# A change to a kernel

A Trainium2 kernel in raw Bass. Each change is traced through the code before it is run; then its result is given, and at the end why.

## The inputs

From the reference program:

~~~python
kernel_name = 'mk_xattn_seq_d1_seqx_r8_172d52'
_drawn_inputs = setup_inputs
def setup_inputs(seed: int=0):
    np.random.seed(seed)
    _w = jnp.asarray
    def _rec_inputs():
        import jax
        import jax.numpy as jnp
        _rk = jax.random.key(seed)
        x = 7.22e-05 + 1 * jax.random.normal(jax.random.fold_in(_rk, 1), (8, 100, 128), jnp.float32)
        _lenS = 100 - jax.random.randint(jax.random.fold_in(_rk, 7), (8,), 0, max(1, 100 // 4) + 1, jnp.int32)
        _lenS2 = 1444 - jax.random.randint(jax.random.fold_in(_rk, 8), (8,), 0, max(1, 1444 // 4) + 1, jnp.int32)
        _ctx_1024P = jax.random.normal(jax.random.fold_in(_rk, 11), (8, 16, 128), jnp.float32)
        _ctx_1024c = jax.random.dirichlet(jax.random.fold_in(_rk, 511), 0.3 * jnp.ones((16,), jnp.float32), (8, 1444))
        _ctx_1024t = jnp.einsum('bsk,bkd->bsd', _ctx_1024c, _ctx_1024P)
        _ctx_1024t = _ctx_1024t * jax.lax.rsqrt(jnp.mean(jnp.square(_ctx_1024t)) + 1e-12) * 0.953939
        ctx_1024 = 4.13588e-05 + 0.999923 * (_ctx_1024t + 0.3 * jax.random.normal(jax.random.fold_in(_rk, 611), (8, 1444, 128), jnp.float32))
        return (x, ctx_1024)
    x, ctx_1024 = _rec_inputs()
    def _L0_xattn_setup():
        import jax, jax.numpy as jnp
        import numpy as np
        N_HEAD, M_DIM, K_DIM, V_DIM = (16, 128, 64, 64)
        LN_EPS = 1e-05
        key = jax.random.key(seed)
        ks = jax.random.split(key, 10)
        B, L = (4, 256)
        q = jax.random.normal(ks[0], (B, L, M_DIM), dtype=jnp.float32)
        k = jax.random.normal(ks[1], (B, L, M_DIM), dtype=jnp.float32)
        v = jax.random.normal(ks[2], (B, L, M_DIM), dtype=jnp.float32)
        s = 1.0 / np.sqrt(M_DIM)
        W_qs = jax.random.normal(ks[3], (M_DIM, N_HEAD * K_DIM), dtype=jnp.float32) * s
        W_ks = jax.random.normal(ks[4], (M_DIM, N_HEAD * K_DIM), dtype=jnp.float32) * s
        W_vs = jax.random.normal(ks[5], (M_DIM, N_HEAD * V_DIM), dtype=jnp.float32) * s
        fc_w = jax.random.normal(ks[6], (N_HEAD * V_DIM, M_DIM), dtype=jnp.float32) * (1.0 / np.sqrt(N_HEAD * V_DIM))
        fc_b = jnp.zeros((M_DIM,), dtype=jnp.float32)
        ln_g = jnp.ones((M_DIM,), dtype=jnp.float32)
        ln_b = jnp.zeros((M_DIM,), dtype=jnp.float32)
        return {'q': q, 'k': k, 'v': v, 'W_qs': W_qs, 'W_ks': W_ks, 'W_vs': W_vs, 'fc_w': fc_w, 'fc_b': fc_b, 'ln_g': ln_g, 'ln_b': ln_b}
    _L0_xattn_all = _L0_xattn_setup()
    _L0_xattn_in = {k: v for k, v in _L0_xattn_all.items() if k in ('W_qs', 'W_ks', 'W_vs', 'fc_w', 'fc_b', 'ln_g', 'ln_b')}
    del _L0_xattn_all
    return {'x': x, 'ctx_1024': ctx_1024, 'L0_xattn_W_qs': _L0_xattn_in['W_qs'], 'L0_xattn_W_ks': _L0_xattn_in['W_ks'], 'L0_xattn_W_vs': _L0_xattn_in['W_vs'], 'L0_xattn_fc_w': _L0_xattn_in['fc_w'], 'L0_xattn_fc_b': _L0_xattn_in['fc_b'], 'L0_xattn_ln_g': _L0_xattn_in['ln_g'], 'L0_xattn_ln_b': _L0_xattn_in['ln_b']}
def setup_inputs(seed=0):
    import zlib
    import numpy as np
    out = dict(_drawn_inputs(seed))
    spreads = {'L0_xattn_fc_b': (0.0, 0.1), 'L0_xattn_ln_g': (1.0, 0.2), 'L0_xattn_ln_b': (0.0, 0.1)}
    factors = {}
    for name, (base, spread) in spreads.items():
        noise = np.random.default_rng([zlib.crc32(name.encode()), seed]).standard_normal(out[name].shape)
        drawn = base * np.exp(spread * noise) if base else spread * noise
        out[name] = jnp.asarray(drawn.astype(out[name].dtype))
    for name, factor in factors.items():
        out[name] = (out[name] * factor).astype(out[name].dtype)
    return out
~~~

## The kernel

This version passes the check below. Parts that the changes do not touch are left out, as marked.

~~~python
from contextlib import ExitStack
import concourse.bass as bass
from concourse import mybir
F32 = mybir.dt.float32
F32R = mybir.dt.float32r
U16 = mybir.dt.uint16
ALU = mybir.AluOpType
ACT = mybir.ActivationFunctionType
AX = mybir.AxisListType
P = 128
HEADS = 16
WARM_UP, KEEP_WARM = 8, 3
KD = 64
TEMPERATURE = float(KD) ** 0.5
LN_EPS = 1e-5
SLOTS = 12
CHUNKS = 3
CS = SLOTS // CHUNKS
QG = 4
RING = 5
TBANKS = 2
GROUPS = [range(0, 3), range(3, 6), range(6, 9), range(9, 13)]
# ... lines 23 to 35 stand in the diff
BEFORE = {1: [0], 2: [1], 3: [2], LOOP: [3, LOOP], LAST: [LOOP]}
NEXT_CTX = {6: [("ctxT", 0)], 8: [("ctxT", 1)], 10: [("ctxT", 2)]}
SIDES = [{t: NEXT_CTX.get(t, []) + ([("proj", 0)] if kind and t == PROJ_STEP else []) for t in range(13)}
         for kind in range(LAST)] + [{PROJ_STEP: [("proj", 0)]}]
for kind, t, e in ((0, 3, ("M", 1)), (0, 3, ("M", 2)), (0, 4, ("M", 3)), (1, 3, ("X", 1))):
    SIDES[kind][t].append(e)
Q_STEPS = [(0, t) for t in range(5, 13) for _ in range(2 - len(NEXT_CTX.get(t, [])))] + [(1, t) for t in range(3)]
Q_STEPS += [(1, t) for t in (5, 7, 9)] + [(2, t) for t in (0, 1, 2, 3, 5, 7, 9)] + [(3, t) for t in (0, 1, 2, 3, 5, 7)]
for n, (kind, t) in enumerate(Q_STEPS):
    SIDES[kind][t].append(("Q", n))
def cross_attention(nc, x, ctx, w_q, w_k, w_v, fc_w, fc_b, ln_g, ln_b, out):
    B, Q, D = x.shape
    K = ctx.shape[1]
    V = fc_w.shape[1]
    ROWS = HEADS * Q
    TILES = -(-ROWS // P)
    PAIRS = HEADS * KD // P
    WHALF = HEADS * KD // 2
    FULL = SLOTS - 1
    REST = K - P * FULL
    STACK = 3 * REST
    LOW = slice(64, 64 + REST)
    assert [b for some in SETS for b in some] == list(range(1, B)) and len(Q_STEPS) == len(SETS) * HEADS
    assert D == P and V == P and Q <= P and TILES == GROUPS[-1].stop
    assert 32 < REST and STACK <= P and LOW.stop <= STACK and LOW.start % 32 == 0
    def full_slots(c):
        return range(CS * c, min(CS * c + CS, FULL))
    def keys_of(s):
        return slice(P * s, P * s + P) if s < FULL else slice(P * FULL, K)
    WIDTH = [512, 512, K - 1024]
    START = [0, 512, 1024]
    assert CS * P == 512 and 0 < WIDTH[-1] <= 512
    def rows(t):
        return min(P, ROWS - P * t)
    def group_of(t):
        return next(g for g in range(NG) if t in GROUPS[g])
    def group_rows(g):
        return sum(rows(t) for t in GROUPS[g])
    def ready_heads(g):
        return P * GROUPS[g].start // Q
    NC = CHUNKS * TILES
    assert rows(TILES - 1) == FOLD and FOLD_SLOTS == 2 * CHUNKS and FOLD_WIDTH >= P + REST
    def folded(t):
        return t == TILES - 1
    def folded_keys(h, c):
        start = min(P * (FOLD_SLOTS * h + 2 * c), K - FOLD_WIDTH)
        return slice(start, start + FOLD_WIDTH)
# ... lines 83 to 99 left out
        before = by_dma(kind).index(t)
# ... lines 101 to 157 left out
    with ExitStack() as stack:
# ... lines 159 to 176 left out
        turned_halves = [sb(f"turned{i}", [P, 2 * PS, P], U16) for i in range(TURNED_BUFS)]
        joined = [sb(f"joined{i}", [P, PS, P]) for i in range(PARTS)]
# ... lines 179 to 217 left out
        q_store_hi = nc.dram_tensor("q_store_hi", [B - 1, P, ROWS], F32, kind="Internal").ap()
        q_store_lo = nc.dram_tensor("q_store_lo", [B - 1, P, ROWS], F32, kind="Internal").ap()
        recip_line = nc.dram_tensor("recip_line", [NG, P * len(GROUPS[-1])], F32, kind="Internal").ap()
        ring = [stack.enter_context(nc.psum_tensor(f"ring{i}", [P, 512], F32)) for i in range(RING)]
        tbank = [stack.enter_context(nc.psum_tensor(f"tbank{i}", [P, CS, P], F32)) for i in range(TBANKS)]
        pv = stack.enter_context(nc.psum_tensor("pv", [P, 512], F32))
        banks = ring + [pv] + [bank[:, :, :].rearrange("p s r -> p (s r)") for bank in tbank]
        ident_zeroed, ident_ready = sem("ident_zeroed"), sem("ident_ready")
        filler_set = sem("filler_set")
        cut_filled, cut_ready = sem("cut_filled"), sem("cut_ready")
        rest_hi_done, rest_cut_done, ctx_rest_done = sem("rest_hi_done"), sem("rest_cut_done"), sem("ctx_rest_done")
        x_first_loaded, x_loaded, wv_loaded = sem("x_first_loaded"), sem("x_loaded"), sem("wv_loaded")
        wq_loaded = [sem(f"wq_loaded{i}") for i in range(2)]
        wk_loaded = [sem(f"wk_loaded{i}") for i in range(2)]
        fc_loaded, rows_loaded, ctx_loaded = sem("fc_loaded"), sem("rows_loaded"), sem("ctx_loaded")
        zeros_set = sem("zeros_set")
        start_filled = sem("start_filled")
        start_copied, start_copied_act = sem("start_copied"), sem("start_copied_act")
        x_res_ready = sem("x_res_ready")
        scores_ready = sem("scores_ready")
        chunk_max = sem("chunk_max")
        max_ready = sem("max_ready")
        fold_max_ready, fold_swapped = sem("fold_max_ready"), sem("fold_swapped")
        fold_sum_moved, fold_sum_ready = sem("fold_sum_moved"), sem("fold_sum_ready")
        exp_done = sem("exp_done")
        wt_ready = sem("wt_ready")
        wt_hi_done = sem("wt_hi_done")
        wt_lo_done = sem("wt_lo_done")
        halved, joined_done = sem("halved"), sem("joined_done")
        turned_done = [sem(f"turned_done{i}") for i in range(PARTS)]
        dma_hi_done, dma_late_hi_done = sem("dma_hi_done"), sem("dma_late_hi_done")
        dma_lo_done, dma_rest_done = sem("dma_lo_done"), sem("dma_rest_done")
        pv_done = sem("pv_done")
        total_ready = sem("total_ready")
        recip_ready = sem("recip_ready")
        recip_stored = sem("recip_stored")
        rows_spread = sem("rows_spread")
        attended_done = sem("attended_done")
        q_ready, q_hi_done, q_lo_done = sem("q_ready"), sem("q_hi_done"), sem("q_lo_done")
        A_hi_done, A_lo_done = sem("A_hi_done"), sem("A_lo_done")
        xT_ready, xT_hi_done, xT_lo_done = sem("xT_ready"), sem("xT_hi_done"), sem("xT_lo_done")
        q_stored = [[sem(f"q_stored{i}_{j}") for j in range(STAGES[i])] for i in range(len(SETS))]
        q_loaded = [sem(f"q_loaded{i}") for i in range(QBLOCKS)]
        ctxT_ready, ctxT_hi_done, ctxT_lo_done = sem("ctxT_ready"), sem("ctxT_hi_done"), sem("ctxT_lo_done")
        ctx_hi_done, ctx_lo_done = sem("ctx_hi_done"), sem("ctx_lo_done")
        proj_ready = sem("proj_ready")
        y_ready, mean_ready = sem("y_ready"), sem("mean_ready")
        squares_ready, z_ready = sem("squares_ready"), sem("z_ready")
# ... lines 266 to 272 stand in the diff
            body(B - 1, LAST)
        def read_out(e, b):
            what, t, n = e
            if what == "s":
                return exp_done, b * NC + (CHUNKS * t + n + 1)
            if what == "Q":
                return q_lo_done, QBLOCKS + n + 1
            if what == "X":
                return xT_lo_done, n + 1
            if what == "M":
                return copied(("M", n))
            if what == "ctxT":
                return ctxT_lo_done, b * CHUNKS + (CHUNKS + n + 1)
            return y_ready, b
        def stage_of(n):
            i, h = set_of(n)
            w = Q * len(SETS[i])
            slot = h % STAGES[i]
            return [stage[:, (2 * slot + half) * w:(2 * slot + half + 1) * w] for half in range(2)]
        def stored_to(i, h):
            return [(q_stored[i][j], len(range(j, h + 1, STAGES[i])) * 32) for j in range(min(h + 1, STAGES[i]))]
        def copied(e):
            by_act = e in BY_ACT
            mine = [f for f in plain if (f in BY_ACT) == by_act]
            return (start_copied_act if by_act else start_copied), mine.index(e) + 1
        def start_read_out(e):
            if e[0] in ("s", "q", "ctxT", "X"):
                n = CHUNKS * e[1] + e[2] if e[0] == "s" else e[1]
                return {"s": exp_done, "q": q_lo_done, "ctxT": ctxT_lo_done, "X": xT_lo_done}[e[0]], n + 1
            return copied(e)
        def bank(e, kind):
            return banks[bank_of[kind][e]]
        def bank_free(e, b, kind):
            def last_in(kind, until=None):
                return [f for f in in_order[kind][:until] if bank_of[kind][f] == bank_of[kind][e]][-1:]
            here = in_order[kind].index(e)
            if kind == 0:
                return [start_read_out(f) if len(f) == 2 else read_out(f, b) for f in last_in(0, here)]
            if last_in(kind, here):
                return [read_out(f, b) for f in last_in(kind, here)]
            mine = bank_of[kind][e]
            ends = {[f for f in in_order[k] if bank_of[k][f] == mine][-1] for k in BEFORE[kind]}
            return [read_out(f, b - 1) for f in sorted(ends)]
        def heads_of(e):
            what, n = e
            if what == "A" and n < 4:
                return slice(4 * (n // 2) + n % 2, 4 * (n // 2) + n % 2 + 3, 2)
# ... lines 320 to 338 left out
        def _(sp):
# ... lines 340 to 357 left out
            def spread_reciprocals(b, g, first):
                n = len(GROUPS[g])
                sp.wait_ge(recip_stored, b * 16 * NG + 16 * (g + 1))
                if not (first and g == 0):
                    sp.wait_ge(attended_done, b * NG + g)
                sp.dma_start(recip_rows[:, 0:P * n], recip_line[g:g + 1, 0:P * n].broadcast_to([P, P * n]))\
                  .then_inc(rows_spread, 16)
            def store_queries(n):
                i, h = set_of(n)
                sp.wait_ge(q_lo_done, QBLOCKS + n + 1)
                for store, part in zip((q_store_hi, q_store_lo), stage_of(n)):
                    sp.dma_start(store[SETS[i].start - 1:SETS[i].stop - 1, :, Q * h:Q * h + Q].rearrange("b p q -> p b q"),
                                 part.rearrange("p (b q) -> p b q", q=Q).bitcast(F32))\
                      .then_inc(q_stored[i][h % STAGES[i]], 16)
            def load_queries(b, n, kind):
                if kind in (1, LOOP):
                    for stored in stored_to(0 if kind == 1 else 1, QG * n + QG - 1):
                        sp.wait_ge(*stored)
                sp.wait_ge(scores_ready, (b - 1) * NC + CHUNKS * (last_tile_of(n) + 1))
                for store, q in ((q_store_hi, q_hi), (q_store_lo, q_lo)):
                    for there, some in query_places(n):
                        part = slice(QB * n + some.start, QB * n + some.stop)
                        sp.dma_start(q[:, there].bitcast(F32), store[bass.ds(b - 1, 1), :, part].rearrange("b p q -> p (b q)"))\
                          .then_inc(q_loaded[n], 16)
            LOADS = {2: [(1, 0)], 5: [(1, 1)], 8: [(1, 2)], 11: [(1, 3)]}
            FIRST_LOADS = {9: [(1, 0)], 12: [(1, 1)]}
            SECOND_LOADS = {0: [(0, 2)], 4: [(0, 3)]}
            CTX_STEP = 3
            GROUP_STARTS = [group.start for group in GROUPS]
            def turn_part(n, p):
                sp.wait_ge(halved, n * PARTS + (p + 1))
                if n * PARTS + p >= TURNED_BUFS:
                    sp.wait_ge(joined_done, n * PARTS + p + 1 - TURNED_BUFS)
                sp.dma_start_transpose(turned_halves[(n * PARTS + p) % TURNED_BUFS][:, :, :], halves[p])\
                  .then_inc(turned_done[p], 16)
            def side_stores(kind, t):
                for what, n in sides(kind, t):
                    if what == "Q":
                        store_queries(n)
            def body(b, kind):
                for t in range(TILES):
                    g = group_of(t)
                    if t in by_dma(kind):
                        n = dma_tile(b, kind, t)
                        bb, gg = (b, g - 1) if g else (b - 1, NG - 1)
                        turn_part(n, 0)
                        turn_part(n, 1)
# ... lines 405 to 411 stand in the diff
                        sp.wait_ge(ctxT_ready, b * CHUNKS + CHUNKS)
                        load_full(sp, b + 1)
                        load_rest(sp, b + 1)
                    if t + 1 < TILES and t + 1 not in GROUP_STARTS:
                        side_stores(kind, t)
                    elif kind == LAST and t == TILES - 1:
                        side_stores(kind, t)
                        store_reciprocals(b, g)
                        spread_reciprocals(b, g, False)
                    loads = FIRST_LOADS.get(t, []) if kind == 0 else LOADS.get(t, []) if kind != LAST else []
                    if kind == 1:
                        loads = SECOND_LOADS.get(t, []) + loads
                    for ahead, n in loads:
                        load_queries(b + ahead, n, LOOP if kind in (3, LOOP) else kind + ahead)
            batches(body)
            sp.wait_ge(result_ready, B - 1)
            sp.dma_start(out[0:B - 1].rearrange("b q d -> q b d"), z[:, 0:B - 1, :]).then_inc(stored, 16)
            sp.wait_ge(result_ready, B)
            sp.dma_start(out[B - 1], z[:, B - 1, :]).then_inc(stored, 16)
            sp.wait_ge(stored, 32)
        @block.gpsimd
        def _(pool):
            pool.memset(ident[:, :], 0.0).then_inc(ident_zeroed, 1)
            pool.wait_ge(ident_zeroed, 1)
            pool.affine_select(out=ident[:, :], in_=ident[:, :], compare_op=ALU.not_equal, fill=1.0, base=0,
                               pattern=[[-1, P]], channel_multiplier=1).then_inc(ident_ready, 1)
            pool.memset(one[:, :, :], 1.0).then_inc(filler_set, 1)
            for part in (q_hi, q_lo):
                for zero in (ROWS - FOLD, ROWS + FOLD):
                    pool.memset(part[:, zero:zero + FOLD].bitcast(F32), 0.0).then_inc(filler_set, 1)
            for i in range(2):
                pool.memset(weights[:, i, P * FULL + STACK:P * SLOTS], 0.0).then_inc(filler_set, 1)
            pool.memset(cut[:, :], 1.0).then_inc(cut_filled, 1)
            pool.wait_ge(cut_filled, 1)
            for n, half in enumerate((0, LOW.start)):
                pool.affine_select(out=cut[half:half + 64, :], in_=cut[half:half + 64, :], compare_op=ALU.is_ge,
                                   fill=0.0, base=-REST, pattern=[[0, 1]], channel_multiplier=1).then_inc(cut_ready, 1)
                pool.wait_ge(cut_ready, n + 1)
            def stack_rest(b):
                rest = ctx_in[0:STACK, FULL, :]
                pool.tensor_tensor(rest_hi[0:STACK, :], rest, one[0:STACK, 0, :].broadcast_to([STACK, P]), ALU.mult)\
                    .then_inc(rest_hi_done, 1)
                pool.wait_ge(rest_hi_done, b + 1)
                pool.tensor_tensor(rest_cut[0:STACK, :], rest_hi[0:STACK, :].bitcast(F32),
                                   cut[0:STACK, :].broadcast_to([STACK, P]), ALU.mult).then_inc(rest_cut_done, 1)
                pool.wait_ge(rest_cut_done, b + 1)
                pool.tensor_tensor(ctx_rest[0:STACK, :], rest, rest_cut[0:STACK, :], ALU.subtract)\
                    .then_inc(ctx_rest_done, 1)
            def context_halves(b, c, first):
# ... lines 461 to 464 left out
                if not first:
# ... lines 466 to 473 left out
            def halve(b, n, t, p):
                last_chunk = (P * PS * (p + 1) - 1) // (CS * P)
                pool.wait_ge(exp_done, b * NC + (CHUNKS * t + last_chunk + 1))
                if n:
                    pool.wait_ge(dma_lo_done, (n - 1) * PARTS + p + 1)
                    if p == PARTS - 1:
                        pool.wait_ge(dma_rest_done, n)
                words = weights[:, t % 2, P * PS * p:P * PS * (p + 1)].bitcast(U16)
                pool.tensor_copy(halves[p].rearrange("p (h k) -> p h k", h=2), words.rearrange("p (k h) -> p h k", h=2))\
                    .then_inc(halved, 1)
            def join(n, p):
                pool.wait_ge(turned_done[p], (n + 1) * 16)
                words = joined[p][:, :, :].rearrange("p s r -> p (s r)").bitcast(U16)
                source = turned_halves[(n * PARTS + p) % TURNED_BUFS]
                pool.tensor_copy(words.rearrange("p (k h) -> p h k", h=2),
                                 source[:, :, :].rearrange("p (h s) r -> p h (s r)", h=2)).then_inc(joined_done, 1)
            def low_part(n, g, p):
                count = min(PS, FULL - PS * p)
                slots = slice(PS * p, PS * p + count)
                pool.wait_ge(*high_done(n, p))
                pool.tensor_tensor(wt_lo[g % 2][:, slots, 0:P], joined[p][:, 0:count, :],
                                   wt_hi[g % 2][:, slots, 0:P].bitcast(F32), ALU.subtract).then_inc(dma_lo_done, 1)
            def add_bias(part):
                some = slice(0, SETS[0].stop) if part == 0 else slice(SETS[1].start, B)
                pool.wait_ge(xT_ready, part + 1)
                pool.wait_ge(x_first_loaded, 16)
                pool.wait_ge(x_loaded, 16)
                pool.wait_ge(rows_loaded, 48)
                pool.tensor_tensor(x_in[:, some, :], x_in[:, some, :],
                                   rows_in[:, 0:1, :].broadcast_to([Q, some.stop - some.start, P]), ALU.add)\
                    .then_inc(x_res_ready, 1)
            def merged_halves():
                pool.wait_ge(start_filled, filled(("wvT", 1)))
                for n in range(6):
                    pool.wait_ge(*copied(("A", n)))
                for n in range(4):
                    part = (slice(0, P), slice(4 * n, 4 * n + 4))
                    pool.tensor_tensor(A_hi[part], A[part], one[:, :, :].broadcast_to([P, 4, P]), ALU.mult)\
                        .then_inc(A_hi_done, 1)
                    pool.wait_ge(A_hi_done, n + 1)
                    pool.tensor_tensor(A_lo[part], A[part], A_hi[part].bitcast(F32), ALU.subtract)\
                        .then_inc(A_lo_done, 1)
            def body(b, kind):
                first = kind == 0
                if first:
                    pool.wait_ge(filler_set, 7)
                    for c in range(CHUNKS):
                        context_halves(b, c, first)
# ... lines 522 to 534 stand in the diff
                    join(n, 1)
# ... lines 536 to 549 stand in the diff
        @block.tensor
        def _(pe):
            def wait_for_bank(e, b, kind):
                for free in bank_free(e, b, kind):
                    pe.wait_ge(*free)
            def scores(dst, parity, t, c):
                if folded(t):
                    o = dst[:, 0:FOLD_WIDTH]
                    for h, lhs in enumerate((slice(ROWS, ROWS + P), slice(ROWS - FOLD, ROWS + FOLD))):
                        keys = folded_keys(h, c)
                        pe.matmul(o, q_hi[:, lhs], ctxT_hi[:, parity, keys], start=(h == 0), stop=False)
                        pe.matmul(o, q_hi[:, lhs], ctxT_lo[:, parity, keys], start=False, stop=False)
                        done = pe.matmul(o, q_lo[:, lhs], ctxT_hi[:, parity, keys], start=False, stop=(h == 1))
                    done.then_inc(scores_ready, 1)
                    return
                lhs = slice(P * t, P * t + P)
                keys = slice(START[c], START[c] + WIDTH[c])
                o = dst[:, 0:WIDTH[c]]
                pe.matmul(o, q_hi[:, lhs], ctxT_hi[:, parity, keys], start=True, stop=False)
                pe.matmul(o, q_hi[:, lhs], ctxT_lo[:, parity, keys], start=False, stop=False)
                pe.matmul(o, q_lo[:, lhs], ctxT_hi[:, parity, keys], start=False, stop=True).then_inc(scores_ready, 1)
            def transpose_ctx(dst, c):
                for i in range(CS):
                    s = CS * c + i
                    n = P if s < FULL else REST
                    last = pe.transpose(dst[:, P * i:P * i + n], ctx_in[0:n, s, :], ident[0:n, 0:n])
                last.then_inc(ctxT_ready, 1)
            def project_queries(dst, n):
                for i in range(QG):
                    last = pe.matmul(dst[:, Q * i:Q * i + Q], A[:, QG * n + i, :], xT[:, :],
                                     start=True, stop=True)
                last.then_inc(q_ready, 1)
            def transpose_x(dst, some):
                for i, b in enumerate(some):
                    last = pe.transpose(dst[:, Q * i:Q * i + Q], x_in[:, b, :], ident[0:Q, 0:Q])
                return last
            def project_set(dst, n):
                i, h = set_of(n)
                o = dst[:, 0:Q * len(SETS[i])]
                pe.wait_ge(A_lo_done, h // 4 + 1)
                pe.wait_ge(xT_lo_done, i + 1)
                pe.matmul(o, A_hi[:, h, :], xT_hi[:, set_rows(i)], start=True, stop=False)
                pe.matmul(o, A_lo[:, h, :], xT_hi[:, set_rows(i)], start=False, stop=False)
                pe.matmul(o, A_hi[:, h, :], xT_lo[:, set_rows(i)], start=False, stop=True).then_inc(q_ready, 1)
            def transpose_w(dst, source, n):
                for i in range(4):
                    pair = 4 * n + i
# ... lines 597 to 653 left out
            def body(b, kind):
                first, last = kind == 0, kind == LAST
                def next_scores(t, c):
# ... lines 657 to 660 left out
                    if c == 0 and (tile == 0 or q_block_of(tile) > q_block_of(tile - 1)):
                        if first and not ahead:
# ... lines 663 to 669 left out
                def transpose_weights(t, c):
# ... lines 671 to 673 left out
                    if first and k < TBANKS:
# ... lines 675 to 705 left out
                def context_product(t, part=None):
                    g = group_of(t)
                    if first and g == 0:
# ... lines 709 to 712 left out
                    for s in slots:
# ... lines 714 to 719 left out
                        if kind or g > 1:
                            n = dma_tile(b, kind, GROUPS[g - 1].start) if g else dma_tile(b, kind, 0) - 1
                            if s % PS == 0:
                                pe.wait_ge(dma_lo_done, n * PARTS + (s // PS + 1))
                            if s == FULL:
                                pe.wait_ge(dma_rest_done, n + 1)
                        if s == 0 and first and g == 1:
# ... lines 727 to 730 left out
                for t in range(TILES):
                    ahead = not (last and t == TILES - 1)
                    for c in range(CHUNKS):
# ... lines 734 to 745 left out
                        if first and t < LATE_STEPS:
# ... lines 747 to 772 left out
            for c in range(CHUNKS):
# ... lines 774 to 776 left out
                for s in range(CS * c, CS * c + CS):
                    n = dma_tile(B - 1, LAST, GROUPS[-1].start)
                    if s % PS == 0:
                        pe.wait_ge(dma_lo_done, n * PARTS + (s // PS + 1))
# ... lines 781 to 788 left out
        def _(act):
# ... lines 790 to 842 left out
                    q_high(src, e[1])
                elif e[0] == "X":
                    xT_high(src, e[1])
                elif e[0] == "ctxT":
                    ctxT_high(src, 0, e[1])
                elif e[0] == "s":
                    if e[2] == 0:
                        act.wait_ge(max_ready, 1)
                    exp_chunk(src, 0, 0, e[2])
                elif e in BY_ACT:
                    copy_start(e, src)
            def copy_start(e, src):
                act.wait_ge(start_filled, filled(e))
                dst, scale = place(e)
                act.activation(dst, by_head(e, src), ACT.Copy, scale=scale).then_inc(start_copied_act, 1)
            for e in early:
                start(e)
            def sum_squares(count):
                act.wait_ge(mean_ready, count)
                act.activation(squared[:, :], y[:, :], ACT.Square, bias=neg_mean[:, 0:1], accum_out=squares[:, :])\
                   .then_inc(squares_ready, 1)
            def side(b, t, kind):
                if t == PROJ_STEP + 1 and kind:
                    sum_squares(b)
                for what, n in sides(kind, t):
                    src = bank((what, t, n), kind)
                    if (what, n) in BY_ACT:
                        copy_start((what, n), src)
                    elif what == "Q":
                        set_high(src, n)
                    elif what == "X":
                        xT_high(src, n)
                    elif what == "ctxT":
                        ctxT_high(src, b + 1, n)
            def folded_high(b, kind, t, n):
                k, g = turn(kind, t, n), group_of(t)
                at, slots = P * (t - GROUPS[g].start), FOLD_TURNS[n]
                act.wait_ge(wt_ready, turned(b, kind, k + 1))
                halves_of = wt_hi[g % 2][:, :, at:at + FOLD].rearrange("p (h s) r -> p h s r", h=2)
                act.activation(halves_of[:, :, slots.start:slots.stop, :],
                               tbank[k % TBANKS][:, 0:len(slots), :].rearrange("p s (h r) -> p h s r", h=2),
                               ACT.Copy).then_inc(wt_hi_done, 1)
            def body(b, kind):
                first, last = kind == 0, kind == LAST
                for t in range(TILES):
                    g = group_of(t)
                    r = rows(t)
# ... lines 890 to 896 stand in the diff
                    for c in range(CHUNKS):
                        if t - GROUPS[g].start == (GROUPS[g].start in by_dma(kind)) and not (first and g < 2):
                            act.wait_ge(pv_done, (b * NG + (g - 2)) * CHUNKS + c + 1)
                        if folded(t):
                            if c:
                                folded_high(b, kind, t, c - 1)
                        elif t not in by_dma(kind):
                            k = turn(kind, t, c)
                            act.wait_ge(wt_ready, turned(b, kind, k + 1))
                            act.activation(wt_hi[g % 2][:, CS * c:CS * c + CS, at:at + r],
                                           tbank[k % TBANKS][:, :, 0:r], ACT.Copy).then_inc(wt_hi_done, 1)
                        if first and t < LATE_STEPS and c < CHUNKS - 1:
                            start(LATE[t, c])
                    if not (last and t == TILES - 1):
                        tile, bb = (0, b + 1) if t == TILES - 1 else (t + 1, b)
                        act.wait_ge(max_ready, bb * TILES + tile + 1)
                        for c in range(CHUNKS):
                            e = ("s", t + 1, c)
                            src = bank(e, kind)
                            if tile == 0:
                                act.wait_ge(wt_ready, turned(bb, 1, folded_turn(c)))
                            if tile - 2 in by_dma(kind) and c == 0:
                                act.wait_ge(halved, dma_tile(b, kind, tile - 2) * PARTS + PARTS)
                            exp_chunk(src, bb, tile, c)
                    if first and t < LATE_STEPS:
                        start(LATE[t, CHUNKS - 1])
                    side(b, t, kind)
            batches(body)
            act.wait_ge(var_ready, B - 1)
            act.activation(std[:, 0:B - 1], var[:, 0:B - 1], ACT.Sqrt).then_inc(std_ready, 1)
            sum_squares(B)
            act.wait_ge(var_ready, B)
            act.activation(std[:, B - 1:B], var[:, B - 1:B], ACT.Sqrt).then_inc(std_ready, 1)
        @block.vector
        def _(dve):
            def chunk_maximum(src, b, t, c):
                dve.wait_ge(scores_ready, b * NC + (CHUNKS * t + c + 1))
                width = FOLD_WIDTH if folded(t) else WIDTH[c]
                dve.tensor_reduce(mx[:, t, c:c + 1], src[:, 0:width], AX.X, ALU.max).then_inc(chunk_max, 1)
            def tile_maximum(b, t):
                dve.wait_ge(chunk_max, b * NC + CHUNKS * (t + 1))
                if folded(t):
                    dve.tensor_reduce(fold_max[:, :], mx[:, t, :], AX.X, ALU.max, negate=True)\
                       .then_inc(fold_max_ready, 1)
                    dve.wait_ge(fold_max_ready, b + 1)
                    dve.tensor_copy(fold_swap[0:FOLD, :], fold_max[FOLD:P, :]).then_inc(fold_swapped, 1)
                    dve.tensor_copy(fold_swap[FOLD:P, :], fold_max[0:FOLD, :]).then_inc(fold_swapped, 1)
# ... lines 944 to 1051 left out
            def body(b, kind):
                first, last = kind == 0, kind == LAST
                for t in range(TILES):
# ... lines 1055 to 1059 left out
                            return
                        tile, bb = (0, b + 1) if t == TILES - 1 else (t + 1, b)
                        chunk_maximum(bank(("s", t + 1, c), kind), bb, tile, c)
                        if c == CHUNKS - 1:
                            tile_maximum(bb, tile)
                    def low_half(c):
                        if t in by_dma(kind):
                            return
                        if folded(t) and c == 0:
                            return
                        k = turn(kind, t, c - 1 if folded(t) else c)
                        dve.wait_ge(wt_hi_done, turned(b, kind, k + 1))
                        if folded(t):
                            slots = FOLD_TURNS[c - 1]
                            for h in range(2):
                                first_slot = FOLD_SLOTS * h + slots.start
                                n = min(len(slots), FULL - first_slot)
                                part, some = slice(first_slot, first_slot + n), slice(FOLD * h, FOLD * h + r)
                                done = dve.tensor_tensor(wt_lo[g % 2][:, part, at:at + r],
                                                         tbank[k % TBANKS][:, 0:n, some],
                                                         wt_hi[g % 2][:, part, at:at + r].bitcast(F32), ALU.subtract)
                            if n < len(slots):
                                both = wt_hi[g % 2][LOW, FULL, at:at + r]
                                done = dve.tensor_tensor(both, tbank[k % TBANKS][LOW, n, some], both.bitcast(F32),
                                                         ALU.subtract)
                            done.then_inc(wt_lo_done, 1)
                            return
                        n = len(full_slots(c))
                        part = slice(CS * c, CS * c + n)
                        done = dve.tensor_tensor(wt_lo[g % 2][:, part, at:at + r], tbank[k % TBANKS][:, 0:n, 0:r],
                                                 wt_hi[g % 2][:, part, at:at + r].bitcast(F32), ALU.subtract)
                        if n < CS:
                            both = wt_hi[g % 2][LOW, FULL, at:at + r]
                            done = dve.tensor_tensor(both, tbank[k % TBANKS][LOW, n, 0:r], both.bitcast(F32),
                                                     ALU.subtract)
                        done.then_inc(wt_lo_done, 1)
                    def high_part(tile, p):
                        n, of = dma_tile(b, kind, tile), group_of(tile)
                        dve.wait_ge(joined_done, n * PARTS + (p + 1))
                        dve.tensor_scalar(wt_hi[of % 2][:, PS * p:PS * p + PS, 0:P], joined[p][:, :, :], 1.0, None,
                                          ALU.mult).then_inc(dma_hi_done, 1)
                    if t == GROUPS[g].start:
                        if first and g == 2:
                            dve.wait_ge(A_lo_done, 4)
                        if g > 1:
                            attend(b, g - 2)
                        elif not first:
# ... lines 1107 to 1113 stand in the diff
                    low_half(0)
                    next_maximum(1)
                    if first and t < LATE_STEPS:
                        start(LATE[t, 0])
                    next_maximum(2)
                    if t == GROUPS[g].start and (g or not first):
                        reciprocals(*((b, g - 1) if g else (b - 1, NG - 1)))
                    low_half(1)
                    if first and t < LATE_STEPS:
                        start(LATE[t, 1])
                    step_before(b, t - 1, kind) if t else step_before(b - 1, TILES - 1, kind - 1) if kind == 1 else None
                    low_half(2)
                    if t - 3 in by_dma(kind):
                        n, there = dma_tile(b, kind, t - 3), group_of(t - 3)
                        dve.wait_ge(*high_done(n, PARTS - 1))
                        both = wt_hi[there % 2][LOW, FULL, 0:P]
                        dve.tensor_tensor(both, joined[PARTS - 1][LOW, PS - 1, :], both.bitcast(F32), ALU.subtract)\
                           .then_inc(dma_rest_done, 1)
                    if first and t < LATE_STEPS:
                        start(LATE[t, CHUNKS - 1])
                    if last and t == TILES - 1:
                        reciprocals(b, g)
            batches(body)
            def finish(b0, b1, count):
                dve.wait_ge(std_ready, count)
                dve.reciprocal(rstd[:, b0:b1], std[:, b0:b1]).then_inc(rstd_ready, 1)
                dve.wait_ge(rstd_ready, count)
                dve.wait_ge(z_ready, b1)
                for b in range(b0, b1):
                    dve.scalar_tensor_tensor(z[:, b, :], z[:, b, :], rstd[:, b:b + 1], rows_in[:, 2, :],
                                             ALU.mult, ALU.add).then_inc(result_ready, 1)
            attend(B - 1, NG - 2)
            finish(0, B - 1, 1)
            attend(B - 1, NG - 1, bank(LAST_PRODUCT, LAST))
            normalise(bank(LAST_PROJ, LAST), B - 1, B)
            variance(B - 1, B)
            finish(B - 1, B, 2)
_INS = ["x", "ctx_1024", "L0_xattn_W_qs", "L0_xattn_W_ks", "L0_xattn_W_vs", "L0_xattn_fc_w", "L0_xattn_fc_b",
        "L0_xattn_ln_g", "L0_xattn_ln_b"]
def kernel(**inputs):
    import numpy as _np
    import concourse.bacc as _bacc
    from concourse import mybir as _mybir
    from concourse.bass_utils import run_bass_kernel_spmd as _run
    nc = _bacc.Bacc("TRN2", target_bir_lowering=False, num_devices=1)
    arrays, args = {}, []
    for name in _INS:
# ... lines 1161 to 1168 left out
~~~

## The check

Each version is built for the chip and then run in the instruction-level simulator with its race detector on. The run must end, and the outputs must be finite and agree with the reference within bounds. A version can fail by a data race, a semaphore race, a deadlock, NaN or inf, wrong values, a read of memory that it has not written, or a refusal by the build. The simulator fills memory that was never written with NaN and refuses most reads of bytes that still belong to an earlier tile.

## Change 1, to the kernel above

~~~diff
--- before.py
+++ after.py
@@ -23,13 +23,13 @@
 NG = len(GROUPS)
 PRODUCT_SLOTS = [4, 4, 4, 5, 3, 4, 4, 4, 4, 4, 2, 3, 3]
 PROJ_STEP = 4
-PARTS = 4
+PARTS = 3
 FOLD = 64
 FOLD_SLOTS = SLOTS // 2
 FOLD_WIDTH = 2 * 128
 FOLD_TURNS = [range(0, 4), range(4, 6)]
 PS = SLOTS // PARTS
-TURNED_BUFS = 3
+TURNED_BUFS = 2
 SETS = [range(1, 4), range(4, 8)]
 STAGES = [3, 2]
 LOOP, LAST = 4, 5
@@ -266,7 +266,7 @@
         var_ready, std_ready, rstd_ready = sem("var_ready"), sem("std_ready"), sem("rstd_ready")
         result_ready, stored = sem("result_ready"), sem("stored")
         def high_done(n, p):
-            return (dma_hi_done, n * 2 + p + 1) if p < 2 else (dma_late_hi_done, n * 2 + p - 1)
+            return (dma_hi_done, n + 1) if p < 1 else (dma_late_hi_done, n * 2 + p)
         def batches(body):
             for b in range(B - 1):
                 body(b, min(b, LOOP))
@@ -405,7 +405,6 @@
                         side_stores(*((kind, t - 1) if t else (min(b - 1, LOOP), TILES - 1)))
                         store_reciprocals(bb, gg)
                         turn_part(n, 2)
-                        turn_part(n, 3)
                         spread_reciprocals(bb, gg, bb == 0)
                     if t == CTX_STEP and kind != LAST:
                         sp.wait_ge(ctx_lo_done, b * CHUNKS + CHUNKS)
@@ -522,13 +521,10 @@
                     merged_halves()
                 for t in by_dma(kind):
                     n, g = dma_tile(b, kind, t), group_of(t)
-                    halve(b, n, t, 0)
-                    halve(b, n, t, 1)
-                    if g > 1 or (g and not first):
-                        low_part(n - 1, g - 1, 2)
-                        low_part(n - 1, g - 1, 3)
-                    halve(b, n, t, 2)
-                    halve(b, n, t, 3)
+                    for p in range(PARTS):
+                        if p and (g > 1 or (g and not first)):
+                            low_part(n - 1, g - 1, p)
+                        halve(b, n, t, p)
                     if g == 1 and not first:
                         context_halves(b, 2, first)
                     join(n, 0)
@@ -536,14 +532,12 @@
                     if g == 0:
                         context_halves(b, 0, first)
                     join(n, 2)
-                    join(n, 3)
                     if g == 0:
                         context_halves(b, 1, first)
                     low_part(n, g, 0)
-                    low_part(n, g, 1)
                     if g == NG - 1:
+                        low_part(n, g, 1)
                         low_part(n, g, 2)
-                        low_part(n, g, 3)
                     if kind in (0, 1) and g == NG - 1:
                         add_bias(kind)
             batches(body)
@@ -890,7 +884,7 @@
                     at = P * (t - GROUPS[g].start)
                     if t - 3 in by_dma(kind):
                         n, of = dma_tile(b, kind, t - 3), group_of(t - 3)
-                        for p in (2, 3):
+                        for p in (1, 2):
                             act.wait_ge(joined_done, n * PARTS + (p + 1))
                             act.activation(wt_hi[of % 2][:, PS * p:PS * p + PS, 0:P], joined[p][:, :, :], ACT.Copy)\
                                .then_inc(dma_late_hi_done, 1)
@@ -1107,7 +1101,6 @@
                             attend(b - 1, g + NG - 2)
                     if t - 2 in by_dma(kind):
                         high_part(t - 2, 0)
-                        high_part(t - 2, 1)
                     next_maximum(0)
                     if t == PROJ_STEP + 2 and not first:
                         variance(b - 1, b)
~~~

### Trace

1. The hunks in order.
- Constants: `PARTS` 4 to 3, so `PS = SLOTS // PARTS` goes 3 to 4; `TURNED_BUFS` 3 to 2. These size `turned_halves`, `joined`, `turned_done` and the parts of `weights`.
- `high_done`: part 0 on `dma_hi_done`, parts 1 and 2 on `dma_late_hi_done`.
- SP: `turn_part(n, 3)` is gone.
- Pool: `halve` becomes a loop with `low_part(n - 1, g - 1, p)` before parts 1 and 2.
- Pool: `join(n, 3)` is gone; `low_part` 1 moves out of its own group into the next one, or to the tail for the last group.
- ACT: late high copies are parts 1, 2 instead of 2, 3.
- DVE: `high_part(t - 2, 1)` is gone.

2. Shapes and coverage. Part p holds slots 4p to 4p+3: 0-3, 4-7, 8-11, all 12. In `halve`, `last_chunk = (512(p+1) - 1) // 512 = p`, so each part waits for exactly the exp chunk of 512 keys that it reads.
`low_part` with p=2 has `count = min(4, 11 - 8) = 3`, slots 8-10. Slot 11 is `joined[PARTS - 1][LOW, PS - 1, :]`, that is `joined[2]` index 3, slot 8+3 = 11. This matches `wt_hi[..][LOW, FULL, 0:P]`.
Each turned buffer is [128, 8, 128] U16, 2048 bytes, two of them 4096 bytes against 3 x 1536 = 4608. `joined` stays at 6144 bytes. The allocation of `halves` is left out. The printed use splits a part evenly in two with `h=2`, and 1024 2-byte columns fill the 8 blocks of 128. The transpose keeps its 2-byte dtype and SBUF destination, on SP, which the Trainium skill's DMA page requires.

3. Do the high counters match their waits? DVE now increments `dma_hi_done` once per n: `n + 1` for p=0. ACT increments `dma_late_hi_done` twice per n, p=1 then p=2: after tile n the values are 2n+1 and 2n+2, and `n * 2 + p` gives exactly those. For n=0: 1, 2; for n=5: 11, 12. Each counter has one engine adding to it in order, so no different increment can satisfy a wait.

4. Does `dma_lo_done` still rise in order n*3+1, +2, +3? The first batch's DMA tiles are taken as 3, 6, 9, from PE's `if kind or g > 1` with `GROUPS[g - 1].start`; `by_dma` itself is left out.
- n=0 (g=1, first): no previous low parts; `low_part(0,1,0)` gives 1.
- n=1 (g=2): `halve` 0, `low_part(0,1,1)` gives 2, `halve` 1, `low_part(0,1,2)` gives 3, `halve` 2, later part 0 gives 4.
- n=2 (g=3): 5, 6, then its own 7, 8, 9 in the tail.
- n=3 (g=0 of the next batch): no previous parts owed, since the tail did them; part 0 gives 10.
- n=4 (g=1, not first): 11, 12. The order holds, and PE's `n * PARTS + (s // PS + 1)` at s = 0, 4, 8 names parts 0, 1, 2.

5. Does `halve` wait on something behind itself on Pool? `halve(n, 1)` wants `(n - 1) * 3 + 2`, raised by `low_part(n - 1, g - 1, 1)` just before it in the loop. `halve(n, 2)` wants `(n - 1) * 3 + 3`, likewise just before. For g=0 both come from the previous tail. `halve(n, 0)` wants part 0, raised in the previous group step. No self-block on these counts.

6. Do the two turned buffers stay safe? With m = 3n+p, the buffer is m % 2. SP waits `joined_done` >= m - 1 before the write, which covers join of m - 2, the previous holder. Trip n=0: m=0, 1 free; m=2 waits 1, `join(0, 0)`. Trip n=1: m=3 waits 2, m=4 waits 3, m=5 waits 4, `join(1, 0)`.
Can `join(n, 0)` wait for `turn_part(n, 2)`? It waits only `turned_done[0]`; its Pool predecessors are the three halves and, at g=1, `context_halves(b, 2)`. The old m = 4n+3 also needed `joined_done` >= 4n+1 before the reciprocal spread, so the same join preceded that spread.

7. New edge: `low_part` 1 now needs ACT's late copy. Take group 0, tile 0, kind 2. ACT runs parts 1 and 2 at t=3, before its chunk loop, waiting only on `joined_done`. Those joins are in Pool's g=0 step.
Pool then does part 0, waiting on DVE's `high_part` at t=2, then goes to t=3: `halve(n, 0)` needs exp of tile 3 chunk 0, done in ACT's step 2. Then `low_part` 1 needs ACT's opening of step 3. Nothing there needs PE's step 3.

8. Could PE's product in step 3 close a cycle? `PRODUCT_SLOTS[3]` is 5, so slots 0-4 of group 0; s=4 now waits for part 1, which comes from step 7's chain. Formerly s=3 waited on an early DVE part.
Scores of tile 3 belong to the step before, and ACT's opening of step 3 uses nothing from PE step 3. The wait is later but acyclic. Steps 4 and 5 take slots 5-7 and 8-11; s=8 needs part 2, Pool after `halve(n, 1)`. Groups at 6 and 9 take s=4 in steps 7 and 10, which is easier. The batch tail needs parts 1, 2 of tile 9, copied by ACT at t=12 and lowered in Pool's g=3 tail.

9. Could SP be stuck? `turn_part(n, 1)` now needs `halve(n, 1)`, hence ACT's opening of step t, ahead of `side_stores` for t-1. Would ACT's step t-1 need those stores?
Kind 0: Q5 at step 8 is stored by SP at step 9; it needs Q2, stored at SP's step 6 or earlier on the non-deferred path. Q6 and Q7 at step 9 need Q3 and Q4, stored at SP step 7. Kind 1 step 1: Q14 reuses Q11's slot, stored at SP step 0 behind `halve(n, 1)` of tile 0, which needs only the previous tail and exps of ACT's step 12. Kind 2: Q21 at step 2 needs Q19 from step 0; its own deferred store is needed by Q23 at step 5. The exact stage wait is in `set_high`, left out; `stored_to` fixes the modulus at 3 and 2. No cycle.

10. Does `dma_rest_done` block? `halve(n, 2)` at tile 3 wants the rest of tile 0, done by DVE at t=3 after `next_maximum(2)`, i.e. scores of tile 4 from PE step 3. PE issues those scores ahead of its product in step 3, which is what needs `low_part` 1; Pool issues that before `halve(n, 2)` in any case. Also DVE waits `high_done(n, 2)`, from ACT's opening, not from Pool. ACT's exp for tile 5 waits `halved` for tile 3, later in step 4. Closed.

11. Data races on moved writes. ACT now writes `wt_hi` slots 4-7. Old readers are the product two groups back; ACT waited `pv_done` for all chunks at the group's second step, before its t-3 copy. Pool's `wt_lo` write follows `high_done`, so inherits that order. PE reads only after `dma_lo_done`, or `dma_rest_done` for slot 11.
`joined[1]` is rewritten by `join(n + 1, 1)` after `halve(n + 1, 1)`, whose wait covers the ACT and Pool readers; `joined[2]` adds DVE's rest read through `dma_rest_done`. `halves[p]` is rewritten after its transpose landed, by the joined, high, low chain. Pool's reads of `joined` pass through `joined_done` and `high_done`, so the Trainium skill's GPSIMD warning about consecutive Pool instructions is met.

12. Forecast: coverage, counters, buffers and cross-engine order all close. The riskiest new access is PE's s=4 read in step 3, released by `low_part(n - 1, g - 1, p)` ahead of `halve(n, b..., 1)` in the Pool loop (the call is `halve(b, n, t, p)` with p=1), after ACT's `for p in (1, 2)`. What remains uncertain is any left-out line that encodes the old part size. A pass is expected.

Verdict before the run: it passes the check (chance of passing: 88 in 100).

### Result

The version passed the check. It also gave the right result on a Trainium2 chip.

## Why change 1 passed

A near version deadlocked:

~~~text
DeadlockException: Deadlock detected!
simulate(): machine quiescent with 50 timeline(s) still parked — deadlock:
  core 0 I-2136: parked on SemWait { wait: SyncWait { sync_type: semaphore, id: 141, ant_name: Some("dma_lo_done"), wait_mode: sem_ge_imm, wait_value: Some(2), wait_reg: None }, receive_overhead_ns: 29 }
  core 0 I-6420: parked on SemWait { wait: SyncWait { sync_type: semaphore, id: 134, ant_name: Some("halved"), wait_mode: sem_ge_imm, wait_value: Some(6), wait_reg: None }, receive_overhead_ns: 8 }
~~~

From that version to this one:

~~~diff
--- before.py
+++ after.py
@@ -522,10 +522,8 @@
                 for t in by_dma(kind):
                     n, g = dma_tile(b, kind, t), group_of(t)
-                    halve(b, n, t, 0)
-                    halve(b, n, t, 1)
-                    if g > 1 or (g and not first):
-                        low_part(n - 1, g - 1, 1)
-                        low_part(n - 1, g - 1, 2)
-                    halve(b, n, t, 2)
+                    for p in range(PARTS):
+                        if p and (g > 1 or (g and not first)):
+                            low_part(n - 1, g - 1, p)
+                        halve(b, n, t, p)
                     if g == 1 and not first:
                         context_halves(b, 2, first)
~~~

The change could most easily have broken on the Pool engine's own order. `halve(b, n, t, p)` waits `dma_lo_done` for `(n - 1) * PARTS + p + 1`, which only the previous tile's `low_part` of the same p raises. Parts 1 and 2 are now finished one DMA tile late, except in the last group. So `low_part(n - 1, g - 1, p)` must be issued before `halve(b, n, t, p)`, which the loop does for p = 1 and p = 2.

The near version issued `halve(b, n, t, 1)` ahead of `low_part(n - 1, g - 1, 1)`. For n = 1 that halve waits (1 - 1) * 3 + 1 + 1 = 2, while tile n = 0 has raised only part 0, a value of 1. The message shows `dma_lo_done` parked at 2, likely this Pool wait, though PE waits for the same value at slot 4. `halved` parked at 6 fits ACT's `dma_tile(b, kind, tile - 2) * PARTS + PARTS`, 1 * 3 + 3, starved of the later halves.

In the starting kernel the four-part order was safe because `low_part(n, g, 1)` was issued in its own group's step. The deciding rule comes from the code: a Pool wait whose only increment stands later in Pool's program never returns.

The trace in hindsight. No step that the forecast rests on is false. Step 6's list of the Pool predecessors of `join(n, 0)` leaves out the `low_part(n - 1, g - 1, p)` calls that the loop puts before `halve` 1 and 2, and step 2's "512 keys" does not fit the last chunk, whose width is `K - 1024`, 420 keys; neither slip changes the outcome. Step 5 decided it: it takes the wait `(n - 1) * 3 + 2` and finds its increment just before it in the loop, the exact pair that the near version reversed. Step 4's running counts of `dma_lo_done` recount correctly, as do the counters of step 3 and the buffer waits of step 6. Step 4 took the DMA tiles 3, 6, 9 from PE's condition because `by_dma` is left out; step 8's product order and step 9's stage wait in `set_high` also rest on left-out lines. The pass, in the simulator and on a chip, settles that these doubts do not break the version.

To carry over. When a change defers part of a tile's work to the next tile's step on the same engine, check for every part that the deferred increment is issued before that engine's wait on it, with the wait value worked out for the second trip.
